# A change to a kernel

A Trainium2 kernel in raw Bass. Each change is traced through the code before it is run; then its result is given, and at the end why.

## The inputs

From the reference program:

~~~python
kernel_name = 'mk_recurrent_d1_jaxref_r4_87cc1a'
_drawn_inputs = setup_inputs
def setup_inputs(seed: int=0):
    np.random.seed(seed)
    _w = jnp.asarray
    def _L0_attn_setup():
        import jax, jax.numpy as jnp
        import numpy as np
        H = 512
        Q_RANK = 64
        SCALE = float(np.sqrt(Q_RANK))
        key = jax.random.key(seed)
        k_x, k_s, k_a, k_o, k_b = jax.random.split(key, 5)
        B, L = (4, 1024)
        x = jax.random.normal(k_x, (B, L, H), dtype=jnp.float32)
        Ws = jax.random.normal(k_s, (H, Q_RANK), dtype=jnp.float32) / np.sqrt(H)
        Wa = jax.random.normal(k_a, (H, Q_RANK), dtype=jnp.float32) / np.sqrt(H)
        Wo = jax.random.normal(k_o, (H, H), dtype=jnp.float32) / np.sqrt(H)
        bo = jax.random.normal(k_b, (H,), dtype=jnp.float32) * 0.01
        return {'x': x, 'Ws': Ws, 'Wa': Wa, 'Wo': Wo, 'bo': bo}
    _L0_attn_in = _L0_attn_setup()
    def _L0_ffn_setup():
        import jax, jax.numpy as jnp
        import numpy as np
        _FP4_LUT = jnp.array([0.0, 0.5, 1.0, 1.5, 2.0, 3.0, 4.0, 6.0, -0.0, -0.5, -1.0, -1.5, -2.0, -3.0, -4.0, -6.0], dtype=jnp.float32)
        GROUP_SIZE = 128
        EPS = 1e-06
        def _dequant_fp4(packed_i32, scales_f16, group_size):
            out_f, in_p = packed_i32.shape
            w = packed_i32.astype(jnp.uint32)
            shifts = jnp.arange(8, dtype=jnp.uint32) * 4
            nib = w[:, :, None] >> shifts & jnp.uint32(15)
            vals = _FP4_LUT[nib.astype(jnp.int32)].reshape(out_f, in_p * 8)
            s = scales_f16.astype(jnp.float32).T
            s_full = jnp.repeat(s, group_size, axis=1)
            return vals * s_full
        key = jax.random.key(seed)
        k1, k2, k3, k4, k5 = jax.random.split(key, 5)
        B, S, H, I = (4, 512, 512, 1408)
        x = jax.random.normal(k1, (B, S, H), dtype=jnp.float32)
        gate_up_packed = jax.random.randint(k2, (2 * I, H // 8), 0, 2147483647, dtype=jnp.int32)
        gate_up_scales = jax.random.uniform(k3, (H // GROUP_SIZE, 2 * I), dtype=jnp.float32).astype(jnp.float16)
        down_packed = jax.random.randint(k4, (H, I // 8), 0, 2147483647, dtype=jnp.int32)
        down_scales = jax.random.uniform(k5, (I // GROUP_SIZE, H), dtype=jnp.float32).astype(jnp.float16)
        return {'x': x, 'gate_up_packed': gate_up_packed, 'gate_up_scales': gate_up_scales, 'down_packed': down_packed, 'down_scales': down_scales}
    _L0_ffn_in = _L0_ffn_setup()
    _d = {'L0_attn_x': _L0_attn_in['x'], 'L0_attn_Ws': _L0_attn_in['Ws'], 'L0_attn_Wa': _L0_attn_in['Wa'], 'L0_attn_Wo': _L0_attn_in['Wo'], 'L0_attn_bo': _L0_attn_in['bo'], 'L0_ffn_gate_up_packed': _L0_ffn_in['gate_up_packed'], 'L0_ffn_gate_up_scales': _L0_ffn_in['gate_up_scales'], 'L0_ffn_down_packed': _L0_ffn_in['down_packed'], 'L0_ffn_down_scales': _L0_ffn_in['down_scales']}
    _x0 = _d['L0_attn_x']
    _d['L0_attn_x'] = jax.random.normal(jax.random.fold_in(jax.random.key(seed), 1), (16, 512, 512), dtype=_x0.dtype)
    del _x0
    return _d
def setup_inputs(seed=0):
    import zlib
    import numpy as np
    out = dict(_drawn_inputs(seed))
    spreads = {}
    factors = {'L0_attn_bo': 8.0}
    for name, (base, spread) in spreads.items():
        noise = np.random.default_rng([zlib.crc32(name.encode()), seed]).standard_normal(out[name].shape)
        drawn = base * np.exp(spread * noise) if base else spread * noise
        out[name] = jnp.asarray(drawn.astype(out[name].dtype))
    for name, factor in factors.items():
        out[name] = (out[name] * factor).astype(out[name].dtype)
    return out
~~~

## The kernel

This version passes the check below. Parts that the changes do not touch are left out, as marked.

~~~python
from contextlib import ExitStack
import concourse.bass as bass
from concourse import mybir
F32 = mybir.dt.float32
F32R = mybir.dt.float32r
F16 = mybir.dt.float16
BF16 = mybir.dt.bfloat16
U16 = mybir.dt.uint16
U32 = mybir.dt.int32
ALU = mybir.AluOpType
ACT = mybir.ActivationFunctionType
AX = mybir.AxisListType
AUX_SLOTS = [("SA", 0), ("V", 0), ("V", 1), ("E", 0), ("V", 2), ("E", 1), ("F", 0), ("V", 3), ("G", 0), ("F", 1),
             ("E", 2), ("G", 1), ("F", 2), ("E", 3), ("G", 2), ("T", 0), ("F", 3), ("T", 1), ("G", 3), ("T", 2),
             ("T", 3), None]
def gated_attention_ffn(nc, x, Ws, Wa, Wo, bo, gu_packed, gu_scales, down_packed, down_scales, out):
    BATCH, SEQ, HID = x.shape
    RANK = Ws.shape[1]
    INNER = gu_packed.shape[0] // 2
    P = 128
    TT = SEQ // P
    KT = HID // P
    STEPS = INNER // P
# ... lines 24 to 34 left out
    with ctx:
# ... lines 36 to 51 left out
        ident = sb("ident", [P, P], F32)
# ... lines 53 to 70 left out
        att = sb("att", [P, TT, HID], F32)
# ... lines 72 to 91 left out
        ring = [pb(f"ring{n}", [P, SEQ], F32) for n in range(3)]
        aux = pb("aux", [P, SEQ], F32)
# ... lines 94 to 111 left out
        raw_gu = x16_1[0:KT, 0:2 * INNER]
        raw_d = x16_1[0:STEPS, 2 * INNER:2 * INNER + HID]
        wsa32 = prob[:, 0, :].rearrange("p (k r) -> p k r", k=KT)
        d32 = prob[0:STEPS, 1, :]
        d_wsa, d_scales, d_gu, d_wo, d_down, d_bo = (
            sem(n) for n in ("d_wsa", "d_scales", "d_gu", "d_wo", "d_down", "d_bo"))
        const_made = sem("const_made")
        scale_cast = sem("scale_cast")
        scale_fill, scale_done = sem("scale_fill"), sem("scale_done")
        wsa_split, wsa_done = sem("wsa_split"), sem("wsa_done")
        wo_fill, wohi_done, wolo_done = sem("wo_fill"), sem("wohi_done"), sem("wolo_done")
        codes, biased, dq = sem("codes"), sem("biased"), sem("dq")
        value_ready, w32_ready = sem("value_ready"), sem("w32_ready")
        gu_fill, gu_done = sem("gu_fill"), sem("gu_done")
        d_fill, dhi_done, dlo_done = sem("d_fill"), sem("dhi_done"), sem("dlo_done")
# ... lines 127 to 130 left out
        gsum, usum, m_done, tanh_done, h_done, hbf_done, hhi_done, hlo_done, down_done = (
            sem(n) for n in ("gsum", "usum", "m_done", "tanh_done", "h_done", "hbf_done", "hhi_done", "hlo_done",
                             "down_done"))
        ready = {k: sem(f"{k}_ready") for k in ("SA", "V", "E", "F", "G", "T")}
# ... lines 135 to 137 left out
        xthi_done, xtlo_done = sem("xthi_done"), sem("xtlo_done")
        sq_done, msq_done, r2_done, ytanh_done, fa_done, fb_done, add_done = (
            sem(n) for n in ("sq_done", "msq_done", "r2_done", "ytanh_done", "fa_done", "fb_done", "add_done"))
        xr_loaded = [sem(f"xr_loaded{n}") for n in range(2)]
        stored = [sem(f"stored{n}") for n in range(TT)]
        ycopy_done = sem("ycopy_done")
        def wait(eng, s, value):
            if not isinstance(value, int) or value > 0:
                eng.wait_ge(s, value)
# ... lines 147 to 161 left out
            iteration(*drain())
        def aux_slot(index, more):
            slot = AUX_SLOTS[index]
# ... lines 165 to 178 stand in the diff
                if more:
                    sp.wait_ge(ready["T"], 4 * b + 4)
                    sp.dma_start(xn[:, :, :], x_v[b + 1]).then_inc(xin_loaded, 16)
                if prev:
                    for t in range(TT):
                        wait(sp, add_done, 4 * (b - 1) + max(t - 1, 0))
                        sp.wait_ge(dlo_done, STEPS)
                        sp.dma_start(fin[:, 4 + t % 2, :], x_v[b - 1][:, t, :])\
                          .then_inc(xr_loaded[t % 2], 16)
                        if t >= 1:
                            sp.wait_ge(add_done, 4 * (b - 1) + t)
                            sp.dma_start(out_v[b - 1][:, t - 1, :], fin[:, t - 1, :])\
                              .then_inc(stored[t - 1], 16)
                    sp.wait_ge(add_done, 4 * (b - 1) + TT)
                    sp.dma_start(out_v[b - 1][:, TT - 1, :], fin[:, TT - 1, :])\
                      .then_inc(stored[TT - 1], 16)
            run_batches(sp, iteration)
            for t in range(TT):
                sp.wait_ge(stored[t], 16 * BATCH)
        @block.tensor
        def _(pe):
            pe.wait_ge(const_made, 5)
            pe.wait_ge(xn_done, 4)
            for k in range(KT):
                for t in range(TT):
                    last = nc.tensor.transpose(x0_bank[k][:, t * P:(t + 1) * P], xn[:, t, k * P:(k + 1) * P],
                                               ident[:, :])
                last.then_inc(ready["T"], 1)
            pe.wait_ge(d_scales, 32)
            for t in range(2 * STEPS):
                last = nc.tensor.transpose(ring[0][:, :].bitcast(F16)[:, t * KT:(t + 1) * KT],
                                           raw_gu[:, t * P:(t + 1) * P], ident16[0:KT, 0:KT])
            last.then_inc(scale_fill, 1)
            pe.wait_ge(scale_cast, 1)
            for k in range(KT):
# ... lines 214 to 227 stand in the diff
                for n in range(2 * KT):
                    last = nc.tensor.transpose(bank[:, :].bitcast(F16)[:, n * P:(n + 1) * P],
                                               values[:, n * P:(n + 1) * P], ident16[:, :])
                last.then_inc(gu_fill, 1)
            def transpose_down(c, bank):
                pe.wait_ge(w32_ready, c + 1)
# ... lines 234 to 242 stand in the diff
                    m = ring_before(n)
# ... lines 244 to 251 stand in the diff
                                                start=(part == 0), stop=(part == 1))
                    last.then_inc(unit_done, 1)
                def down(i, t):
                    if i < 2 and not prev:
                        return
                    ii = (i - 2) % STEPS
                    hs = h_slot(ii)
# ... lines 259 to 265 stand in the diff
                    tt = slice(t * P, (t + 1) * P)
                    nc.tensor.matmul(y[t][:, :], h_hi[:, hs, tt], wd_hi[:, ii, :], start=(ii == 0), stop=False)
# ... lines 268 to 276 stand in the diff
                        index -= 1
                    kind, n = AUX_SLOTS[index] if index >= 0 else ("T", 3)
                    if kind == "T":
                        pe.wait_ge(xtlo_done, 8 * b + 2 * n + 2 + (8 if index >= 0 else 0))
                    elif kind == "SA":
                        pe.wait_ge(sa_lo, 2 * b + 2)
                    else:
                        pe.wait_ge({"V": vlo_done, "E": exp_done, "F": ptlo_done, "G": att_done}[kind], 4 * b + n + 1)
                def aux_work(index):
                    slot = aux_slot(index, more)
                    if slot is None:
                        yield
                        yield
# ... lines 290 to 295 stand in the diff
                            if kind == "SA":
                                pairs = ((wsa_hi, xt_hi), (wsa_hi, xt_lo), (wsa_lo, xt_hi))
                                products += [(w[:, k, :], v[:, k, :]) for w, v in pairs]
# ... lines 299 to 303 left out
                        for m, (lhs, rhs) in enumerate(products):
                            if m == half:
                                yield
                            last = nc.tensor.matmul(aux[:, :], lhs, rhs, start=(m == 0), stop=(m == len(products) - 1))
                    elif kind == "E":
# ... lines 309 to 315 left out
                        last = nc.tensor.matmul(aux[:, q], identb[:, :], maskb[:, :], start=False, stop=True)
                    elif kind == "F":
                        pe.wait_ge(exp_done, 4 * b + n + 1)
                        yield
                        for j in range(n + 1):
                            last = nc.tensor.transpose(aux[:, j * P:(j + 1) * P], prob[:, n % 2, j * P:(j + 1) * P],
                                                       ident[:, :])
                    elif kind == "G":
# ... lines 324 to 332 left out
                        for m, (lhs, rhs) in enumerate(products):
                            if m == half:
                                yield
                            last = nc.tensor.matmul(aux[:, :], lhs, rhs, start=(m == 0), stop=(m == len(products) - 1))
                    else:
                        yield
                        pe.wait_ge(xn_done, 4 * (b + 1) + 4)
                        for t in range(TT):
                            last = nc.tensor.transpose(aux[:, t * P:(t + 1) * P], xn[:, t, n * P:(n + 1) * P],
                                                       ident[:, :])
# ... lines 343 to 354 stand in the diff
                    next(first)
                    unit(i, 2)
                    down(i, 0)
                    unit(i, 3)
                    down(i, 1)
                    unit(i, 4)
                    next(second)
                    unit(i, 5)
# ... lines 363 to 384 stand in the diff
            act.dma_start(wsa32[:, :, RANK:2 * RANK], Wa.rearrange("(k p) r -> p k r", p=P)).then_inc(d_wsa, 16)
            def xt_high(B, par, k, bank):
                act.wait_ge(ready["T"], 4 * B + k + 1)
                if k == 0:
                    wait(act, ready["V"], 4 * B)
                nc.scalar.activation(xt_hi[:, k, :], bank[:, :], ACT.Copy).then_inc(xthi_done, 1)
                nc.scalar.activation(x16[:, par, 0, k, :], bank[:, :], ACT.Copy, scale=XSCALE).then_inc(xthi_done, 1)
            def biased_codes(c):
                act.wait_ge(codes, c + 1)
                if c:
                    act.wait_ge(gu_fill, c)
                    act.wait_ge(w32_ready, c)
                nc.scalar.activation(value16, mag16, ACT.Copy, bias=float(0x3800), scale=float(0x200))\
                    .then_inc(biased, 1)
            def store_gate_up(c, bank):
                act.wait_ge(gu_fill, c + 1)
                dst = w_gu[:, :, :].rearrange("p k (t n) -> p t k n", t=2)[:, :, :, c * P:(c + 1) * P]
                src = bank[:, :].bitcast(F16).rearrange("p (t k n) -> p t k n", t=2, k=KT)
                nc.scalar.activation(dst, src, ACT.Copy).then_inc(gu_done, 1)
# ... lines 404 to 419 stand in the diff
                    G = STEPS * b + i
                    if u == 0:
                        wait(act, m_done, G - 1)
                    elif u == 2:
                        wait(act, gsum, G)
                    elif u == 4:
                        wait(act, hlo_done, G - 1)
                        wait(act, hbf_done, G - 1)
                    else:
                        wait(act, usum, G)
                    act.wait_ge(unit_done, NU * b + UNITS * i + u + 1)
                    dst = acc[:, {0: sp, 2: 4, 4: 2 + sp, 6: 5}[u], :]
                    t = i if u < KT else STEPS + i
                    nc.scalar.activation(dst, ring[SLOTS_OF[UNITS * i + u]][:, :], ACT.Copy,
                                         scale=sc_gu[:, t, u % KT:u % KT + 1]).then_inc(act_evac, 1)
                def gate_tanh(i):
                    act.wait_ge(gsum, STEPS * b + i + 1)
                    wait(act, h_done, STEPS * b + i)
                    nc.scalar.activation(th[:, :], acc[:, (par + i) % 2, :], ACT.Tanh, scale=0.5)\
                        .then_inc(tanh_done, 1)
                def hidden_high(i):
                    act.wait_ge(h_done, STEPS * b + i)
                    wait(act, down_done, 44 * b + 4 * i - 8)
                    nc.scalar.activation(h_hi[:, h_slot(i - 1), :], acc[:, 2 + (par + i - 1) % 2, :], ACT.Copy)\
                        .then_inc(hhi_done, 1)
                def aux_read(index):
# ... lines 446 to 448 left out
                    kind, n = slot
# ... lines 450 to 452 left out
                    if kind == "SA":
                        act.wait_ge(ready[kind], b + 1)
                        wait(act, ready["E"], 4 * b)
                        nc.scalar.activation(s_hi[:, :], aux[0:RANK, :], ACT.Copy).then_inc(sa_hi, 1)
                        nc.scalar.activation(a_hi[:, :], aux[RANK:2 * RANK, :], ACT.Copy).then_inc(sa_hi, 1)
                    elif kind == "V":
                        act.wait_ge(ready[kind], 4 * b + n + 1)
                        wait(act, ready["G"], 4 * b)
                        nc.scalar.activation(v_hi[:, n, :], aux[:, :], ACT.Copy).then_inc(vhi_done, 1)
                    elif kind == "E":
                        act.wait_ge(nb_done, 4 * b + n + 1)
                        wait(act, ready["F"], 4 * b + n - 1)
                        wait(act, rinv_done, 4 * b + n - 3)
                        cols = (n + 1) * P
                        nc.scalar.activation(prob[:, n % 2, 0:cols], aux[:, 0:cols], ACT.Exp,
                                             bias=nbias[:, n:n + 1], scale=QSCALE,
                                             accum_out=rsum[:, n:n + 1]).then_inc(exp_done, 1)
                    elif kind == "F":
                        act.wait_ge(ready[kind], 4 * b + n + 1)
                        wait(act, ready["G"], 4 * b + n)
# ... lines 473 to 479 stand in the diff
                    act.wait_ge(ycopy_done, 4 * (b - 1) + t + 1)
                    wait(act, sq_done, 4 * (b - 1) + t)
                    wait(act, msq_done, 8 * (b - 1))
                    nc.scalar.activation(junk[:, :], fin[:, t, :], ACT.Square, accum_out=ssq[:, t:t + 1])\
                        .then_inc(sq_done, 1)
                def silu_tanh(t):
                    act.wait_ge(r2_done, 4 * (b - 1) + t + 1)
                    wait(act, fb_done, 4 * (b - 1) + t)
                    nc.scalar.activation(fin[:, 6, :], fin[:, t, :], ACT.Tanh, scale=r2[:, t:t + 1])\
# ... lines 489 to 535 stand in the diff
            def bn(B, t):
                dve.wait_ge(xin_loaded, 16 * (B + 1))
                wait(dve, aggr_done, 4 * B)
                nc.vector.bn_stats(stats[:, t, :], xn[:, t, :]).then_inc(bn_done, 1)
            def stats_complete(B):
                dve.wait_ge(bn_done, 4 * B + 4)
                wait(dve, xn_done, 4 * B)
                wait(dve, var_done, B)
            def aggregate(B):
                for t in range(TT):
                    nc.vector.bn_aggr(mv[:, t, :], stats[:, t, :]).then_inc(aggr_done, 1)
            def norm(B, t):
                if t == 0:
                    dve.wait_ge(rstd_done, B + 1)
                    dve.wait_ge(aggr_done, 4 * B + 4)
                nc.vector.tensor_scalar(xn[:, t, :], xn[:, t, :], mv[:, t, 0:1], rstd[:, t:t + 1], ALU.subtract,
                                        ALU.mult).then_inc(xn_done, 1)
            def xt_low(B, par, k, bank):
                dve.wait_ge(xthi_done, 8 * B + 2 * k + 2)
                nc.vector.tensor_tensor(xt_lo[:, k, :], bank[:, :], xt_hi[:, k, :].bitcast(F32), ALU.subtract)\
                    .then_inc(xtlo_done, 1)
                nc.vector.scalar_tensor_tensor(x16[:, par, 1, k, :], bank[:, :], XSCALE, x16[:, par, 0, k, :],
                                               ALU.mult, ALU.subtract).then_inc(xtlo_done, 1)
# ... lines 559 to 563 left out
            def chunk_parts(c):
                gu = pk_gu.rearrange("p (t s) w -> p t s w", t=2)[:, :, c, :].bitcast(U16)
                down = pk_d[:, :, 16 * c:16 * c + 16].bitcast(U16)
# ... lines 567 to 569 left out
            def magnitude_codes(c):
                if c:
                    dve.wait_ge(value_ready, c)
                for src, dst in chunk_parts(c):
                    for k in range(4):
                        last = nc.vector.tensor_scalar(dst[:, :, :, k], src, 4 * k, 7, ALU.logical_shift_right,
                                                       ALU.bitwise_and)
                last.then_inc(codes, 1)
            def magnitudes(c):
                dve.wait_ge(codes, c + 1)
                dve.wait_ge(biased, c + 1)
                link(nc.vector.tensor_scalar(mag16, mag16, float(0x3800), float(0x7000), ALU.mult, ALU.min))
                link(nc.vector.tensor_tensor(value16, mag16, value16, ALU.min))
            def signs(c):
                for src, dst in chunk_parts(c):
                    for k in range(4):
                        last = nc.vector.tensor_scalar(dst[:, :, :, k], src, 12 - 4 * k, 0x8000,
                                                       ALU.logical_shift_left, ALU.bitwise_and)
                link(last)
                value32 = value16.bitcast(U32)
                nc.vector.tensor_tensor(value32, value32, mag[:, :], ALU.bitwise_or).then_inc(value_ready, 1)
            def scaled_down(c):
                dve.wait_ge(value_ready, c + 1)
                if c:
                    dve.wait_ge(d_fill, c)
                nc.vector.tensor_tensor(w32.rearrange("p (k n) -> p k n", n=P),
                                        value16.bitcast(F16)[:, 8 * P:12 * P].rearrange("p (k n) -> p k n", n=P),
                                        sc_d[:, :, c].unsqueeze(2).broadcast_to([P, KT, P]), ALU.mult)\
                    .then_inc(w32_ready, 1)
            def down_low(c, bank):
# ... lines 600 to 617 stand in the diff
            nc.vector.tensor_copy(sc_d[:, :, :],
                                  ring[1][:, 0:KT * 16].rearrange("p (k g) -> p k g", g=16)[:, :, 0:STEPS])\
                .then_inc(dq, 1)
            links[0] += 1
            raw = ring[0][:, :].bitcast(F16)[:, 0:2 * STEPS * KT].rearrange("p (t k) -> p t k", k=KT)
# ... lines 623 to 640 stand in the diff
                    dve.wait_ge(act_evac, NU // 2 * b + KT * i + u // 2 + 1)
                    dve.wait_ge(unit_done, NU * b + UNITS * i + u + 1)
                    dst = acc[:, {1: sp, 3: 4, 5: 2 + sp, 7: 5}[u], :]
                    t = i if u < KT else STEPS + i
                    nc.vector.scalar_tensor_tensor(dst, ring[SLOTS_OF[UNITS * i + u]][:, :],
                                                   sc_gu[:, t, u % KT:u % KT + 1], dst, ALU.mult, ALU.add)\
                        .then_inc(dve_evac, 1)
                def hidden(i):
                    dst = acc[:, 2 + (par + i - 1) % 2, :]
                    dve.wait_ge(m_done, STEPS * b + i)
                    dve.wait_ge(tanh_done, STEPS * b + i)
                    nc.vector.scalar_tensor_tensor(dst, th[:, :], 1.0, dst, ALU.add, ALU.mult).then_inc(h_done, 1)
                    dve.wait_ge(h_done, STEPS * b + i)
                    wait(dve, down_done, 44 * b + 4 * i - 8)
                    nc.vector.tensor_copy(h_bf[:, h_slot(i - 1), :], dst).then_inc(hbf_done, 1)
                def aux_read(index):
# ... lines 657 to 659 left out
                    kind, n = slot
# ... lines 661 to 671 left out
                    elif kind == "E":
                        dve.wait_ge(ready[kind], 4 * b + n + 1)
                        nc.vector.reduce_max(smax[:, n:n + 1], aux[:, 0:(n + 1) * P], AX.X).then_inc(max_done, 1)
# ... lines 675 to 677 left out
                    elif kind == "F":
                        dve.wait_ge(pthi_done, 4 * b + n + 1)
                        cols = (n + 1) * P
                        nc.vector.tensor_tensor(pt_lo[:, 0:cols], aux[:, 0:cols], pt_hi[:, 0:cols].bitcast(F32),
                                                ALU.subtract).then_inc(ptlo_done, 1)
                    else:
                        dve.wait_ge(exp_done, 4 * b + n + 1)
# ... lines 685 to 694 stand in the diff
                    dve.wait_ge(ytanh_done, k + 1)
                    nc.vector.scalar_tensor_tensor(dst, dst, r2[:, t:t + 1], att[:, t, :], ALU.mult,
                                                   ALU.mult).then_inc(fa_done, 1)
                    dve.wait_ge(fa_done, k + 1)
                    nc.vector.scalar_tensor_tensor(dst, fin[:, 6, :], 1.0, dst, ALU.add, ALU.mult)\
                        .then_inc(fb_done, 1)
                if not work:
                    hidden(0)
                    for t in range(TT):
# ... lines 704 to 748 stand in the diff
        def _(pool):
            nc.gpsimd.memset(ident[:, :], 0.0)
# ... lines 751 to 753 left out
            for n, value in enumerate(CONSTS):
                last = nc.gpsimd.memset(const[:, n, :], value)
            last.then_inc(const_made, 1)
            pool.wait_ge(const_made, 1)
            for m in (ident, ident16, identb):
# ... lines 759 to 762 left out
            def rstd_of(B):
                pool.wait_ge(aggr_done, 4 * B + 4)
                wait(pool, xn_done, 4 * B)
                nc.gpsimd.tensor_tensor(vare[:, :], mv[:, :, 1], const[:, 1, :], ALU.add)\
                    .then_inc(var_done, 1)
                pool.wait_ge(var_done, B + 1)
                nc.gpsimd.tensor_tensor(rstd[:, :], vare[:, :], const[:, 0, :], ALU.pow).then_inc(rstd_done, 1)
            rstd_of(0)
            def iteration(b, par, work, prev, more):
# ... lines 772 to 775 left out
                def up_sum_and_product(i):
                    G = STEPS * b + i
                    sp = (par + i - 1) % 2
# ... lines 779 to 782 left out
                    nc.gpsimd.tensor_tensor(dst, dst, acc[:, sp, :], ALU.mult).then_inc(m_done, 1)
                def hidden_low(i):
                    pool.wait_ge(hhi_done, STEPS * b + i)
# ... lines 786 to 788 left out
                def rms(t):
# ... lines 790 to 799 left out
                def add_x(t):
                    k = 4 * (b - 1) + t
                    pool.wait_ge(fb_done, k + 1)
                    pool.wait_ge(xr_loaded[t % 2], 16 * (2 * (b - 1) + t // 2 + 1))
                    dst = fin[:, t, :]
                    nc.gpsimd.tensor_tensor(dst, dst, fin[:, 4 + t % 2, :], ALU.add).then_inc(add_done, 1)
                if not work:
                    up_sum_and_product(0)
                    hidden_low(0)
                    for t in range(TT):
                        rms(t)
                        add_x(t)
                    return
# ... lines 813 to 837 stand in the diff
def kernel(**inputs):
    import numpy as _np
# ... lines 840 to 844 left out
    for name in _INS:
        a = _np.ascontiguousarray(inputs[name])
        arrays[f"in_{name}_dram"] = a
        args.append(nc.dram_tensor(f"in_{name}_dram", a.shape, _mybir.dt.from_np(a.dtype), kind="ExternalInput").ap())
    shape = arrays["in_L0_attn_x_dram"].shape
    out = nc.dram_tensor("out_0_dram", shape, _mybir.dt.from_np(_np.dtype("float32")), kind="ExternalOutput").ap()
# ... lines 851 to 853 left out
~~~

## The check

Each version is built for the chip and then run in the instruction-level simulator with its race detector on. The run must end, and the outputs must be finite and agree with the reference within bounds. A version can fail by a data race, a semaphore race, a deadlock, NaN or inf, wrong values, a read of memory that it has not written, or a refusal by the build. The simulator fills memory that was never written with NaN and refuses most reads of bytes that still belong to an earlier tile.

## Change 1, to the kernel above

~~~diff
--- before.py
+++ after.py
@@ -165,14 +165,19 @@
             return None if slot is None or (slot[0] == "T" and not more) else slot
         def h_slot(i):
             return i % STEPS % 3
-        def chunk_of(b, i):
-            return i + 1 if isinstance(b, int) and b == 0 and i + 1 < STEPS else None
-        x0_bank = y
-        wo_bank = [ring[2], aux, ring[0], ring[1]]
+        def is_first(b):
+            return isinstance(b, int) and b == 0
+        def stored_chunk(b, i):
+            return i + 1 if is_first(b) and i + 1 < STEPS else None
+        def valued_chunk(b, i):
+            return i + 2 if is_first(b) and i + 2 < STEPS else None
+        x0_bank = wo_bank = y
         block = ctx.enter_context(nc.Block())
         @block.sync
         def _(sp):
             sp.dma_start(xn[:, :, :], x_v[0]).then_inc(xin_loaded, 16)
+            sp.dma_start(raw_gu, gu_scales).then_inc(d_scales, 16)
+            sp.dma_start(raw_d, down_scales).then_inc(d_scales, 16)
             sp.dma_start(att[:, :, :], Wo.rearrange("(t p) h -> p t h", p=P)).then_inc(d_wo, 16)
             sp.dma_start(bias[:, :], bo.partition_broadcast(P)).then_inc(d_bo, 16)
             def iteration(b, par, work, prev, more):
@@ -214,14 +219,6 @@
                 last = nc.tensor.transpose(ring[1][:, k * 16:k * 16 + STEPS], d32[:, k * P:(k + 1) * P],
                                            ident[0:STEPS, 0:STEPS])
             last.then_inc(scale_fill, 1)
-            pe.wait_ge(d_wo, 16)
-            for k in range(KT):
-                if k >= 2:
-                    pe.wait_ge(scale_done, k - 1)
-                for t in range(KT):
-                    last = nc.tensor.transpose(wo_bank[k][:, t * P:(t + 1) * P],
-                                               att[:, t, k * P:(k + 1) * P], ident[:, :])
-                last.then_inc(wo_fill, 1)
             def transpose_gate_up(c, bank):
                 pe.wait_ge(value_ready, c + 1)
                 values = value16.bitcast(F16)
@@ -234,9 +231,15 @@
                 for k in range(KT):
                     last = nc.tensor.transpose(bank[:, k * P:(k + 1) * P], w32[:, k * P:(k + 1) * P], ident[:, :])
                 last.then_inc(d_fill, 1)
-            pe.wait_ge(xtlo_done, 4)
-            transpose_gate_up(0, y[0])
-            transpose_down(0, y[1])
+            transpose_gate_up(0, ring[2])
+            pe.wait_ge(d_wo, 16)
+            for k in range(KT):
+                pe.wait_ge(xtlo_done, 2 * k + 2)
+                for t in range(KT):
+                    last = nc.tensor.transpose(wo_bank[k][:, t * P:(t + 1) * P],
+                                               att[:, t, k * P:(k + 1) * P], ident[:, :])
+                last.then_inc(wo_fill, 1)
+            transpose_down(0, aux)
             def iteration(b, par, work, prev, more):
                 def unit(i, u):
                     n, k = UNITS * i + u, u % KT
@@ -244,8 +247,9 @@
                     wait(pe, act_evac if m % 2 == 0 else dve_evac, NU // 2 * b + (m - m % 2) // 2 + 1)
                     if i == 0 and u < KT:
                         pe.wait_ge(xtlo_done, 8 * b + 2 * u + 2)
-                    if isinstance(b, int) and b == 0 and u == 0:
+                    if is_first(b) and u == 0:
                         pe.wait_ge(gu_done, i + 1)
+                        pe.wait_ge(scale_done, 2)
                     o = (i if u < KT else STEPS + i) * P
                     for part in range(2):
                         last = nc.tensor.matmul(ring[SLOTS_OF[n]][:, :], w_gu[:, k, o:o + P], x16[:, par, part, k, :],
@@ -259,7 +263,7 @@
                     if t == 0:
                         pe.wait_ge(hlo_done, STEPS * b + i - 1)
                         pe.wait_ge(hbf_done, STEPS * b + i - 1)
-                    if isinstance(b, int) and b == 0 and t == 0:
+                    if is_first(b) and t == 0:
                         pe.wait_ge(dlo_done, ii + 1)
                     if ii == 0:
                         wait(pe, ycopy_done, 4 * (b - 1) + t + 1)
@@ -268,9 +272,10 @@
                     nc.tensor.matmul(y[t][:, :], h_lo[:, hs, tt], wd_hi[:, ii, :], start=False, stop=False)
                     nc.tensor.matmul(y[t][:, :], h_bf[:, hs, tt], wd_lo[:, ii, :], start=False,
                                      stop=(ii == STEPS - 1)).then_inc(down_done, 1)
-                def aux_bank_free(index, chunks=True):
-                    if chunks and index and index % 2 == 0 and chunk_of(b, index // 2 - 1) is not None:
-                        pe.wait_ge(dlo_done, chunk_of(b, index // 2 - 1) + 1)
+                def aux_bank_free(index, after_chunk=True):
+                    if after_chunk and index % 2 == 0 and (index == 0 or stored_chunk(b, index // 2) is not None)\
+                            and is_first(b):
+                        pe.wait_ge(dlo_done, index // 2 + 2)
                         return
                     index -= 1
                     while index >= 0 and aux_slot(index, more) is None:
@@ -290,6 +295,10 @@
                         return
                     kind, n = slot
                     aux_bank_free(index)
+                    if is_first(b) and kind == "SA":
+                        pe.wait_ge(wsa_done, 1)
+                    if is_first(b) and kind == "V":
+                        pe.wait_ge(wolo_done, KT)
                     if kind in ("SA", "V"):
                         products = []
                         for k in range(KT):
@@ -343,12 +352,40 @@
                     last.then_inc(ready[kind], 1)
                     yield
                 if not work:
-                    for i in range(2):
-                        for t in range(TT):
+                    for t in range(TT):
+                        for i in range(2):
                             down(i, t)
                     return
                 for i in range(STEPS):
                     first, second = aux_work(2 * i), aux_work(2 * i + 1)
+                    if is_first(b):
+                        c = stored_chunk(b, i)
+                        unit(i, 0)
+                        if c is not None:
+                            if i:
+                                aux_bank_free(2 * i, False)
+                            else:
+                                pe.wait_ge(dlo_done, 1)
+                            transpose_gate_up(c, aux)
+                        unit(i, 1)
+                        down(i, 0)
+                        if c is not None:
+                            pe.wait_ge(gu_done, c + 1)
+                            transpose_down(c, aux)
+                        unit(i, 2)
+                        down(i, 1)
+                        next(first)
+                        unit(i, 3)
+                        next(first)
+                        unit(i, 4)
+                        down(i, 2)
+                        unit(i, 5)
+                        next(second)
+                        unit(i, 6)
+                        next(second)
+                        unit(i, 7)
+                        down(i, 3)
+                        continue
                     unit(i, 0)
                     next(first)
                     unit(i, 1)
@@ -363,22 +400,11 @@
                     next(second)
                     unit(i, 6)
                     down(i, 2)
-                    c = chunk_of(b, i)
-                    if c is not None:
-                        aux_bank_free(2 * i + 2, False)
-                        transpose_gate_up(c, aux)
                     unit(i, 7)
                     down(i, 3)
-                    if c is not None:
-                        pe.wait_ge(gu_done, c + 1)
-                        transpose_down(c, aux)
-            pe.wait_ge(wolo_done, KT)
-            pe.wait_ge(wsa_done, 1)
             run_batches(pe, iteration)
         @block.scalar
         def _(act):
-            act.dma_start(raw_gu, gu_scales).then_inc(d_scales, 16)
-            act.dma_start(raw_d, down_scales).then_inc(d_scales, 16)
             act.dma_start(pk_gu, gu_packed.rearrange("(t p) w -> p t w", p=P)).then_inc(d_gu, 16)
             act.dma_start(pk_d, down_packed.rearrange("(t p) w -> p t w", p=P)).then_inc(d_down, 16)
             act.dma_start(wsa32[:, :, 0:RANK], Ws.rearrange("(k p) r -> p k r", p=P)).then_inc(d_wsa, 16)
@@ -404,16 +430,20 @@
             def store_down(c, bank):
                 act.wait_ge(d_fill, c + 1)
                 nc.scalar.activation(wd_hi[:, c, :], bank[:, :], ACT.Copy).then_inc(dhi_done, 1)
+            for k in range(2):
+                xt_high(0, 0, k, x0_bank[k])
             biased_codes(0)
-            for k in range(KT):
+            for k in range(2, KT):
                 xt_high(0, 0, k, x0_bank[k])
             act.wait_ge(d_wsa, 32)
             nc.scalar.activation(wsa_hi[:, :, :], wsa32, ACT.Copy).then_inc(wsa_split, 1)
+            store_gate_up(0, ring[2])
             for k in range(KT):
                 act.wait_ge(wo_fill, k + 1)
                 nc.scalar.activation(wo_hi[:, k, :], wo_bank[k][:, :], ACT.Copy).then_inc(wohi_done, 1)
-            store_gate_up(0, y[0])
-            store_down(0, y[1])
+                if k == 0:
+                    biased_codes(1)
+            store_down(0, aux)
             def iteration(b, par, work, prev, more):
                 def evac(i, u):
                     sp = (par + i) % 2
@@ -473,7 +503,7 @@
                         cols = (n + 1) * P
                         nc.scalar.activation(pt_hi[:, 0:cols], aux[:, 0:cols], ACT.Copy).then_inc(pthi_done, 1)
                 def copy_y(t):
-                    act.wait_ge(down_done, 44 * b + t - 3)
+                    act.wait_ge(down_done, 44 * b + t - 3 if work else 44 * b - 8 + 2 * t + 2)
                     wait(act, stored[t], 16 * (b - 1))
                     nc.scalar.activation(fin[:, t, :], y[t][:, :], ACT.Copy).then_inc(ycopy_done, 1)
                 def sum_of_squares(t):
@@ -489,47 +519,64 @@
                         .then_inc(ytanh_done, 1)
                 if not work:
                     hidden_high(0)
-                    for t in range(TT):
-                        copy_y(t)
-                        sum_of_squares(t)
-                        silu_tanh(t)
+                    for t in range(TT + 1):
+                        if t < TT:
+                            copy_y(t)
+                            sum_of_squares(t)
+                        if t:
+                            silu_tanh(t - 1)
                     return
                 for i in range(STEPS):
-                    c = chunk_of(b, i)
+                    if is_first(b):
+                        evac(i, 0)
+                        c = stored_chunk(b, i)
+                        if c is not None:
+                            store_gate_up(c, aux)
+                            store_down(c, aux)
+                        evac(i, 2)
+                        if valued_chunk(b, i) is not None:
+                            biased_codes(valued_chunk(b, i))
+                        aux_read(2 * i)
+                        evac(i, 4)
+                        if i:
+                            hidden_high(i)
+                        gate_tanh(i)
+                        evac(i, 6)
+                        aux_read(2 * i + 1)
+                        continue
                     evac(i, 0)
                     if prev and i == 2:
                         copy_y(2)
-                        copy_y(3)
                     if prev and i == 3:
-                        silu_tanh(3)
+                        silu_tanh(0)
                     aux_read(2 * i)
                     if prev and i == 2:
-                        sum_of_squares(2)
-                        sum_of_squares(3)
+                        copy_y(3)
                     evac(i, 2)
                     if prev and i == 2:
-                        silu_tanh(0)
+                        sum_of_squares(0)
+                    if prev and i == 3:
+                        silu_tanh(1)
                     evac(i, 4)
                     if i or prev:
                         hidden_high(i)
-                    if c is not None:
-                        biased_codes(c)
                     if prev and i == 2:
-                        silu_tanh(1)
+                        sum_of_squares(1)
+                    if prev and i == 3:
+                        silu_tanh(2)
                     aux_read(2 * i + 1)
                     gate_tanh(i)
                     if prev and i == 1:
                         copy_y(0)
+                    if prev and i == 2:
+                        sum_of_squares(2)
+                    evac(i, 6)
+                    if prev and i == 1:
                         copy_y(1)
                     if prev and i == 2:
-                        silu_tanh(2)
-                    evac(i, 6)
-                    if prev and i == 1:
-                        sum_of_squares(0)
-                        sum_of_squares(1)
-                    if c is not None:
-                        store_gate_up(c, aux)
-                        store_down(c, aux)
+                        sum_of_squares(3)
+                    if prev and i == 3:
+                        silu_tanh(3)
             run_batches(act, iteration)
         @block.vector
         def _(dve):
@@ -600,18 +647,19 @@
                 dve.wait_ge(dhi_done, c + 1)
                 nc.vector.tensor_tensor(wd_lo[:, c, :], bank[:, :], wd_hi[:, c, :].bitcast(F32), ALU.subtract)\
                     .then_inc(dlo_done, 1)
-            dve.wait_ge(d_gu, 16)
-            dve.wait_ge(d_down, 16)
-            magnitude_codes(0)
             for t in range(TT):
                 bn(0, t)
             stats_complete(0)
             aggregate(0)
+            for t in range(TT):
+                norm(0, t)
+            dve.wait_ge(d_gu, 16)
+            dve.wait_ge(d_down, 16)
+            magnitude_codes(0)
             dve.wait_ge(d_scales, 32)
             dve.wait_ge(d_wsa, 32)
             nc.vector.tensor_copy(d32, raw_d).then_inc(scale_cast, 1)
-            for t in range(TT):
-                norm(0, t)
+            xt_low(0, 0, 0, x0_bank[0])
             magnitudes(0)
             signs(0)
             dve.wait_ge(scale_fill, 2)
@@ -623,18 +671,26 @@
             nc.vector.tensor_scalar(sc_gu[:, 0:STEPS, :], raw[:, 0:STEPS, :], 1.0 / XSCALE, None, ALU.mult)
             nc.vector.tensor_scalar(sc_gu[:, STEPS:2 * STEPS, :], raw[:, STEPS:2 * STEPS, :], 0.5 / XSCALE, None,
                                     ALU.mult).then_inc(scale_done, 2)
+            for k in range(1, KT):
+                xt_low(0, 0, k, x0_bank[k])
             dve.wait_ge(dq, links[0])
             scaled_down(0)
-            for k in range(KT):
-                xt_low(0, 0, k, x0_bank[k])
+            magnitude_codes(1)
             dve.wait_ge(wsa_split, 1)
             nc.vector.tensor_tensor(wsa_lo[:, :, :], wsa32, wsa_hi[:, :, :].bitcast(F32), ALU.subtract)\
                 .then_inc(wsa_done, 1)
-            for k in range(KT):
+            def wo_low(k):
                 dve.wait_ge(wohi_done, k + 1)
                 nc.vector.tensor_tensor(wo_lo[:, k, :], wo_bank[k][:, :], wo_hi[:, k, :].bitcast(F32),
                                         ALU.subtract).then_inc(wolo_done, 1)
-            down_low(0, y[1])
+            wo_low(0)
+            magnitudes(1)
+            wo_low(1)
+            signs(1)
+            for k in range(2, KT):
+                wo_low(k)
+            down_low(0, aux)
+            scaled_down(1)
             def iteration(b, par, work, prev, more):
                 def evac(i, u):
                     sp = (par + i) % 2
@@ -685,10 +741,18 @@
                         nc.vector.reciprocal(rinv[:, n:n + 1], rsum[:, n:n + 1]).then_inc(rinv_done, 1)
                         dve.wait_ge(rinv_done, 4 * b + n + 1)
                         dve.wait_ge(ready[kind], 4 * b + n + 1)
-                        if n == 0:
-                            wait(dve, fa_done, 4 * b)
+                        wait(dve, fa_done, 4 * (b - 1) + n + 1)
                         nc.vector.scalar_tensor_tensor(att[:, n, :], aux[:, :], rinv[:, n:n + 1], bias[:, :],
                                                        ALU.mult, ALU.add).then_inc(att_done, 1)
+                def layer_norm_part(i):
+                    if i == 4:
+                        for t in range(TT):
+                            bn(b + 1, t)
+                        stats_complete(b + 1)
+                        aggregate(b + 1)
+                    if i == 6:
+                        for t in range(TT):
+                            norm(b + 1, t)
                 def gated(t):
                     k = 4 * (b - 1) + t
                     dst = fin[:, t, :]
@@ -704,45 +768,65 @@
                         gated(t)
                     return
                 for i in range(STEPS):
-                    c = chunk_of(b, i)
+                    if is_first(b):
+                        c = valued_chunk(b, i)
+                        evac(i, 1)
+                        if stored_chunk(b, i) is not None:
+                            down_low(stored_chunk(b, i), aux)
+                        if c is not None:
+                            magnitude_codes(c)
+                        evac(i, 3)
+                        aux_read(2 * i)
+                        if c is not None:
+                            magnitudes(c)
+                        if i:
+                            hidden(i)
+                        evac(i, 5)
+                        if c is not None:
+                            signs(c)
+                        aux_read(2 * i + 1)
+                        evac(i, 7)
+                        if c is not None:
+                            scaled_down(c)
+                        layer_norm_part(i)
+                        continue
                     evac(i, 1)
-                    if prev and i == 3:
+                    if more and i == 7:
+                        norm(b + 1, 3)
+                    if prev and i == 4:
                         gated(2)
                     aux_read(2 * i)
-                    if c is not None:
-                        magnitude_codes(c)
                     evac(i, 3)
+                    if more and i == 6:
+                        norm(b + 1, 0)
+                    if more and i == 5:
+                        bn(b + 1, 2)
                     if prev and i == 3:
+                        gated(0)
+                    if prev and i == 4:
                         gated(3)
-                    if more and i == 7:
-                        norm(b + 1, 2)
-                        norm(b + 1, 3)
-                    if prev and i == 2:
-                        gated(0)
                     if i or prev:
                         hidden(i)
                     evac(i, 5)
+                    if more and i == 6:
+                        norm(b + 1, 1)
+                    if more and i == 4:
+                        bn(b + 1, 0)
+                    if more and i == 5:
+                        bn(b + 1, 3)
                     aux_read(2 * i + 1)
-                    if c is not None:
-                        magnitudes(c)
-                        signs(c)
-                        scaled_down(c)
-                    if prev and i == 2:
+                    if prev and i == 3:
                         gated(1)
                     if more and i == 5:
                         stats_complete(b + 1)
                     evac(i, 7)
-                    if c is not None:
-                        down_low(c, aux)
                     if more:
-                        if i in (3, 4):
-                            bn(b + 1, 2 * (i - 3))
-                            bn(b + 1, 2 * (i - 3) + 1)
+                        if i == 4:
+                            bn(b + 1, 1)
                         if i == 5:
                             aggregate(b + 1)
                         if i == 6:
-                            norm(b + 1, 0)
-                            norm(b + 1, 1)
+                            norm(b + 1, 2)
             dve.wait_ge(d_bo, 16)
             run_batches(dve, iteration)
         @block.gpsimd
@@ -813,25 +897,26 @@
                 for i in range(STEPS):
                     if i or prev:
                         up_sum_and_product(i)
-                    if prev and i == 2:
-                        rms(0)
+                    if more and i == 6:
+                        rstd_of(b + 1)
+                    if prev and i == 3:
                         rms(1)
-                    if prev and i == 3:
+                    if prev and i == 4:
                         add_x(1)
                     gate_sum(i)
                     if prev and i == 2:
+                        rms(0)
+                    if prev and i == 3:
                         rms(2)
                         rms(3)
-                    if prev and i == 3:
+                    if prev and i == 4:
                         add_x(2)
                     if i or prev:
                         hidden_low(i)
-                    if prev and i == 2:
+                    if prev and i == 3:
                         add_x(0)
-                    if prev and i == 3:
+                    if prev and i == 4:
                         add_x(3)
-                    if more and i == 6:
-                        rstd_of(b + 1)
             run_batches(pool, iteration)
 _INS = ['L0_attn_x', 'L0_attn_Ws', 'L0_attn_Wa', 'L0_attn_Wo', 'L0_attn_bo', 'L0_ffn_gate_up_packed',
         'L0_ffn_gate_up_scales', 'L0_ffn_down_packed', 'L0_ffn_down_scales']
~~~

### Trace

1. The diff, hunk by hunk.
   - Helpers: `chunk_of` becomes `is_first`, `stored_chunk` (i+1) and `valued_chunk` (i+2); `x0_bank = wo_bank = y`.
   - SP queue: takes the two scale DMAs from ACT (`d_scales`).
   - PE prologue: chunk 0 goes to `ring[2]` and `aux`; the Wo transposes move to `y` after `xtlo_done`.
   - `unit`, `down`, `aux_bank_free`, `aux_work`: `scale_done`, `dlo_done`, `wsa_done` and `wolo_done` waits for the first batch.
   - PE loop: a separate order for the first batch; the drain runs t outside, i inside.
   - ACT: prologue order, `copy_y` threshold, drain skew, first-batch order; for later batches `copy_y`, `sum_of_squares` and `silu_tanh` move (`ycopy_done`, `sq_done`, `r2_done`, `fb_done`, `ytanh_done`).
   - DVE: prologue order, `att` guarded by `fa_done` for each n, `layer_norm_part`, and `gated` moves to i = 3 and 4.
   - Pool: `rms`, `add_x` and `rstd_of` move.

2. Prologue banks. Does a Wo transpose into `y[k]` overrun a reader of the x transposes? PE does `pe.wait_ge(xtlo_done, 2 * k + 2)`. Both DVE reads of `x0_bank[k]` increment it, and the DVE instructions follow `xthi_done >= 2*k + 2`, which covers both ACT reads. Closed for k = 0 through 3. `down(2, 0)` of batch 0 first writes `y[0]` for the FFN; PE waited for `wolo_done, KT` at the V slot of i = 0, so Wo is gone by then.

3. Chunk 0 in `ring[2]` and `aux`. `store_gate_up(0, ring[2])` increments `gu_done`, and `unit(0, 0)` waits `gu_done, 1` and `scale_done, 2`, so the ring banks (scales in 0 and 1, codes in 2) are read before units write them. For `aux`, chunk 1 waits `dlo_done, 1`; index 0 then waits `dlo_done, 0 // 2 + 2 = 2`, that is, after `down_low(1, aux)`. At i = 9, c = 10 and index 18 waits 11; at i = 10 no chunk is stored and the ordinary chain of slots applies.

4. Could the prologue stall? ACT `biased_codes(1)` needs `codes` 2, `gu_fill` 1 and `w32_ready` 1. DVE issues `scaled_down(0)` and `magnitude_codes(1)` before it waits `wsa_split` and `wohi_done`, and PE gives `gu_fill` before Wo. DVE `wo_low(0)` waits `wohi_done` 1, which ACT gives before `biased_codes(1)`. `scaled_down(1)` waits `d_fill` 1, which PE gives after the Wo transposes. No cycle.

5. First batch loop, i = 0. PE chunk 1 needs `value_ready` 2 (prologue `signs(1)`) and `w32_ready` 2. DVE then has `evac(0,1)`, `down_low(1)`, `magnitude_codes(2)`; ACT has both stores, `evac(0,2)`, `biased_codes(2)`, with `gu_fill` 2 and `w32_ready` 2 already given. Middle, i = 4: `layer_norm_part` runs four `bn` and the aggregate; i = 6: Pool's `rstd_of(1)` waits `aggr_done` 8, then the norms run, before T slot 15 at i = 7. Last, i = 10: no chunk. This order closes.

6. Drain. PE makes 44·b − 8 `down` increments before it (36 in batch 0, 44 in each later one). With t outside, bank t is complete at 44·b − 8 + 2t + 2, the threshold of `copy_y`: for t = 0, 44·b − 6; for t = 3, 44·b. ACT at t = 1 runs `silu_tanh(0)`, whose output releases DVE `gated(0)`, and `silu_tanh(1)` then waits `fb_done` 4(b−1) + 1. No cycle there.

7. `att` in later batches. G0 (index 8, i = 4) waits `fa_done` 4(b−1) + 1; `gated(0)` stands at i = 3 on the same queue, ahead of it. G1 (index 11, i = 5) comes after `gated(1)`; G2 and G3 come after `gated(3)` at i = 4. Closed by queue order plus the wait.

8. Later batch, i = 1 and 2 on ACT. `copy_y(0)` needs `down(1,0)`, issued after `unit(1,2)`; `copy_y(3)` at i = 2 needs `down(1,3)`. PE `down(2,t)` waits `ycopy_done` 4(b−1) + t + 1, all given before `evac(2,2)`. `sum_of_squares(0)` follows `evac(2,2)`; Pool `rms(0)` follows `gate_sum(2)`. These advance.

9. Later batch, i = 3, with b = 1, the first batch with `prev`. ACT issues: `evac(3,0)`, `silu_tanh(0)`, `aux_read(6)`, `evac(3,2)`, `silu_tanh(1)`, `evac(3,4)`, `hidden_high(3)`, `silu_tanh(2)`, `aux_read(7)`, `gate_tanh(3)`, `evac(3,6)`, `silu_tanh(3)`. DVE issues: `evac(3,1)`, `aux_read(6)`, `evac(3,3)`, `gated(0)`, `hidden(3)`, `evac(3,5)`, `aux_read(7)`, `gated(1)`, `evac(3,7)`.

   `silu_tanh(t)` has `wait(act, fb_done, 4 * (b - 1) + t)`, since `fin[:, 6, :]` is a single buffer. For t = 1 the value is 1: `gated(0)` gives it, needing `ytanh_done` 1 from the earlier `silu_tanh(0)` and DVE `evac(3,3)`, whose ACT partner `evac(3,2)` is already issued. That wait closes.

   For t = 2 the value is 2. Only `gated(0)` and `gated(1)` raise `fb_done` to 2, and `gated(1)` stands behind DVE `aux_read(7)`. Can that read finish while ACT waits?

10. `AUX_SLOTS[7]` is `("V", 3)`. On ACT this slot is `nc.scalar.activation(v_hi[:, n, :], aux[:, :], ACT.Copy).then_inc(vhi_done, 1)`, and it is issued after `silu_tanh(2)`. The DVE branch for V is left out. Its role is visible all the same: PE frees the bank on `vlo_done` alone, and the printed F pair has DVE wait `pthi_done` and subtract `pt_hi`. The low part of V is the remainder after `v_hi`, so the DVE read must wait for `vhi_done` 4·1 + 4 = 8. A passing version could not subtract `v_hi[:, 3, :]` unordered with ACT's write.

    The chain is then: ACT `silu_tanh(2)` waits for `fb_done` 2; that comes from DVE `gated(1)`, behind DVE V3; V3 waits for `vhi_done` 8; that comes from ACT V3, behind `silu_tanh(2)`. The ACT and DVE queues are strict FIFO by the Trainium skill's PSUM page, so neither can go past its wait.

11. Could some other increment break the ring? `fb_done` is incremented only in `gated`; it stands at 0 after batch 0, where `prev` is false, and `gated(0)` makes it 1. `vhi_done` stands at 4 after batch 0, and V0, V1, V2 of batch 1 bring it to 7. Both waits are short by one.

    The old order had no such ring: `silu_tanh(1)` before `aux_read(5)` needed only `gated(0)`, already issued, and `silu_tanh(2)` came after that aux read.

12. Pool for the same step: `rms(1)` after `up_sum_and_product(3)`, then `gate_sum(3)`, `rms(2)`, `rms(3)`. These provide `r2` for t = 2, so `fb_done` alone blocks ACT. With ACT stopped, `evac(3,6)` never frees its ring bank and PE stops too.

13. Weighing. The prologue, first batch and drain closed on their semaphore counts. The ring of steps 9 to 11 is met in batch 1 at step 3 and does not depend on timing; its one unseen link is the DVE wait for `vhi_done`, which the high/low split demands. The forecast is a hang: ACT on `fb_done`, DVE on `vhi_done`.

Verdict before the run: it deadlocks (chance of passing: 4 in 100).

### Result

The version deadlocked.

~~~text
DeadlockException: Deadlock detected!
simulate(): machine quiescent with 8 timeline(s) still parked — deadlock:
  Core 0: ACT waits for DVE, DVE waits for ACT.
  The program has branches, so an instruction said to be still to come may never run.
  Core 0: ACT is stuck at I-3742 (Activation, kernel.py:518): fb_done (Sem167) is 1 and must be >= 2. DVE I-5669 (TensorScalarPtr, kernel.py:763) adds 1 on each pass of its loop, and DVE is stuck in that loop at I-5688; 15 more instructions would add to it.
  Core 0: DVE is stuck at I-5688 (TensorTensor, kernel.py:726): vhi_done (Sem151) is 7 and must be >= 8. ACT I-3567 (Activation, kernel.py:491) adds 1 on each pass of its loop, and ACT is stuck in that loop at I-3742; 11 more instructions would add to it.
  Core 0: SP is stuck at I-110 (DMACopy, kernel.py:195): add_done (Sem168) is 1 and must be >= 2. PL I-7147 (TensorTensor, kernel.py:889) adds 1 on each pass of its loop, and PL is stuck in that loop at I-7151; 15 more instructions would add to it.
  Core 0: PL is stuck at I-7151 (TensorTensor, kernel.py:865): dve_evac (Sem133) is 59 and must be >= 60. DVE I-5511 (TensorScalarPtr, kernel.py:701) adds 1 on each pass of its loop, and DVE is stuck in that loop at I-5688; 131 more instructions would add to it.
  Core 0: PE is stuck at I-1393 (EventSemaphore, just before kernel.py:345): vlo_done (Sem152) is 7 and must be >= 8. DVE I-5548 (TensorTensor, kernel.py:726) adds 1 on each pass 
~~~

## Trying a fix

Steps 9 to 11 found it: ACT's `silu_tanh(2)` holds `fb_done` at 1 of 2, DVE's V3 `vhi_done` at 7 of 8. The same slip follows: `silu_tanh(3)` needs `gated(2)`, behind DVE `evac(4,1)`, which needs ACT's later `evac(4,0)`. Both calls must move later.

~~~diff
--- before.py
+++ after.py
@@ -558,4 +558,6 @@
                     if prev and i == 3:
                         silu_tanh(1)
+                    if prev and i == 4:
+                        silu_tanh(3)
                     evac(i, 4)
                     if i or prev:
@@ -563,6 +565,4 @@
                     if prev and i == 2:
                         sum_of_squares(1)
-                    if prev and i == 3:
-                        silu_tanh(2)
                     aux_read(2 * i + 1)
                     gate_tanh(i)
@@ -577,5 +577,5 @@
                         sum_of_squares(3)
                     if prev and i == 3:
-                        silu_tanh(3)
+                        silu_tanh(2)
             run_batches(act, iteration)
         @block.vector
~~~

ACT now issues V3 and `evac(3,6)` before `silu_tanh(2)`, so `gated(1)` can supply `fb_done` 2. `silu_tanh(3)` follows `evac(4,2)`; `gated(2)` needs only `evac(4,0)`, and `gated(3)` stands behind `evac(4,3)`, whose partner is issued. Both precede `hidden_high(4)`. Counts and buffers stay as they were. The remaining risk is a fault in later steps or the drain, which the run has not reached, or in a left-out wait. Chance of passing: 86 in 100.

The patched version passed the check.

The pass confirms that the new order runs through later batches and the drain; it was not run on a chip. It cures the fault. No run tested the `silu_tanh(3)` move alone. Given up: `silu_tanh(2)` ahead of `gate_tanh(3)` and `evac(3,6)`, and `silu_tanh(3)` within step 3. Moving `gated(1)` ahead of DVE's `aux_read(7)` would open the first ring too (not run), so "Both calls must move later" is too strong for `silu_tanh(2)`. "`gated(2)` needs only `evac(4,0)`" is false: it also needs `silu_tanh(2)` through `ytanh_done`.

## Why change 1 failed

The deciding rule is in the Trainium skill's PSUM page: ScalarE and VectorE queues are strict FIFO. Before the change, `silu_tanh(2)` followed ACT's slot read at step 2, and `silu_tanh(3)` followed `evac(3, 0)`, the partner of the `evac(3, 1)` that stood ahead of `gated(2)`. With these semaphore waits a chip would hang too (not run).

The trace in hindsight. Steps 9 to 11 decided it, and the message confirms their counts.

Step 12 is right that `evac(3,6)` never runs, but false where it makes that ring bank the thing that stops PE. PE had passed the units of step 3 and is parked on `vlo_done`, 7 against 8, which is the bank-free wait for index 8 at step 4; DVE's missing V3 read stops it there.

Step 9 lists `silu_tanh(3)` at the end of step 3, but no step sets it against `gated(2)` at step 4. By the printed order that is a second ring, which the first one hid.

Step 10 inferred DVE's left-out V branch from the high/low split; the message shows that DVE does wait there for `vhi_done`. The patched version's pass settles the prologue, first-batch and drain doubts for the simulator only.

To carry over. When an instruction that waits on a semaphore, or raises one that another engine waits for, moves across a two-engine hand-off, list both queues in issue order and check that the engine that gives does not wait ahead of its half of the hand-off for something the other issues after its half. Carry the list into the next loop step, since a wait at the end of one step can ask for work of the next.
